# A change to a kernel

A Trainium2 kernel in raw Bass. Each change is traced through the code before it is run; then its result is given, and at the end why.

## The inputs

From the reference program:

~~~python
kernel_name = 'mk_decoder_postln_d4_seqx_r4_60b82e'
~~~

The reference program's inputs, by name, type and shape:

~~~text
x: float32 [8, 100, 256]
ctx_1024: float32 [8, 361, 256]
mask_SxS_bc0: bool [100, 100]
mask_Bx1xSxS2_ik0: int32 [8, 1, 100, 361]
L0_attn_Wq: float32 [256, 256]
L0_attn_Wk: float32 [256, 256]
L0_attn_Wv: float32 [256, 256]
L0_attn_Wo: float32 [256, 256]
L0_xattn_Wq: float32 [256, 256]
L0_xattn_bq: float32 [256]
L0_xattn_Wk: float32 [256, 256]
L0_xattn_bk: float32 [256]
L0_xattn_Wv: float32 [256, 256]
L0_xattn_bv: float32 [256]
L0_xattn_Wp: float32 [256, 256]
L0_xattn_bp: float32 [256]
L0_ffn_weight: float32 [256, 256]
L0_ffn_ln_gamma: float32 [256]
L0_ffn_ln_beta: float32 [256]
L1_attn_w_in: float32 [1024, 256]
L1_attn_w_conv: float32 [512, 1, 4]
L1_attn_w_xproj: float32 [96, 512]
L1_attn_w_dt: float32 [512, 64]
L1_attn_b_dt: float32 [512]
L1_attn_A_log: float32 [512, 16]
L1_attn_D: float32 [512]
L1_attn_w_out: float32 [256, 512]
L1_xattn_Wq: float32 [256, 1024]
L1_xattn_bq: float32 [1024]
L1_xattn_Wk: float32 [256, 1024]
L1_xattn_bk: float32 [1024]
L1_xattn_Wv: float32 [256, 1024]
L1_xattn_bv: float32 [1024]
L1_xattn_Wo: float32 [1024, 256]
L1_xattn_bo: float32 [256]
L1_ffn_wq: float32 [256, 256]
L1_ffn_wk: float32 [256, 256]
L1_ffn_wv: float32 [256, 256]
L1_ffn_wp: float32 [256, 256]
L1_ffn_wo: float32 [256, 256]
L1_ffn_ln1_g: float32 [256]
L1_ffn_ln1_b: float32 [256]
L1_ffn_ln2_g: float32 [256]
L1_ffn_ln2_b: float32 [256]
L1_ffn_sel_w: float32 [256, 32]
L1_ffn_keys: float32 [32, 256, 128]
L1_ffn_values: float32 [32, 128, 256]
L2_attn_norm_w: float32 [256]
L2_attn_Wq: float32 [256, 256]
L2_attn_Wk: float32 [256, 256]
L2_attn_Wv: float32 [256, 256]
L2_attn_Wbeta: float32 [8, 256]
L2_attn_bbeta: float32 [8]
L2_attn_Wig: float32 [8, 256]
L2_attn_big: float32 [8]
L2_attn_Wog: float32 [8, 256]
L2_attn_bog: float32 [8]
L2_attn_Wout: float32 [256, 256]
L2_attn_bout: float32 [256]
L2_xattn_Wq: float32 [256, 256]
L2_xattn_Wk: float32 [256, 256]
L2_xattn_Wv: float32 [256, 256]
L2_xattn_hist_W: float32 [256, 512]
L2_xattn_hist_b: float32 [512]
L2_xattn_hist_ln_g: float32 [512]
L2_xattn_hist_ln_b: float32 [512]
L2_xattn_ctx_W1: float32 [512, 128]
L2_xattn_ctx_b1: float32 [128]
L2_xattn_ctx_W2: float32 [128, 1]
L2_xattn_ctx_b2: float32 [1]
L2_xattn_kg_W1: float32 [512, 256]
L2_xattn_kg_b1: float32 [256]
L2_xattn_kg_ln_g: float32 [256]
L2_xattn_kg_ln_b: float32 [256]
L2_xattn_kg_W2: float32 [256, 144]
L2_xattn_kg_b2: float32 [144]
L2_xattn_proj_W: float32 [256, 256]
L2_xattn_proj_b: float32 [256]
L2_ffn_gate_w: float32 [15, 256]
L2_ffn_fc1_w: float32 [15, 512, 256]
L2_ffn_fc1_b: float32 [15, 512]
L2_ffn_geglu_mult: float32 [15, 256]
L2_ffn_fc2_w: float32 [15, 256, 256]
L2_ffn_fc2_b: float32 [15, 256]
L2_ffn_s_fc1_w: float32 [1024, 256]
L2_ffn_s_fc1_b: float32 [1024]
L2_ffn_s_geglu_mult: float32 [512]
L2_ffn_s_fc2_w: float32 [256, 512]
L2_ffn_s_fc2_b: float32 [256]
L3_attn_wqk: float32 [256, 256]
L3_attn_wov: float32 [256, 256]
L3_xattn_W_q: float32 [256, 256]
L3_xattn_W_k: float32 [256, 256]
L3_xattn_W_v: float32 [256, 256]
L3_xattn_W_o: float32 [256, 256]
L3_ffn_g_shared: float32 [256]
L3_ffn_W1_s: float32 [2, 256, 1024]
L3_ffn_b1_s: float32 [2, 1024]
L3_ffn_W2_s: float32 [2, 1024, 256]
L3_ffn_b2_s: float32 [2, 256]
L3_ffn_g_routed: float32 [256]
L3_ffn_W1_r: float32 [8, 256, 1024]
L3_ffn_b1_r: float32 [8, 1024]
L3_ffn_W2_r: float32 [8, 1024, 256]
L3_ffn_b2_r: float32 [8, 256]
L3_ffn_centroids: float32 [256, 8]
~~~

## The kernel

This version passes the check below. Parts that the changes do not touch are left out, as marked.

~~~python
from collections import namedtuple
from contextlib import ExitStack, contextmanager
import numpy as np
import concourse.bass as bass
import concourse.mybir as mybir
F32 = mybir.dt.float32
F32R = mybir.dt.float32r
I32 = mybir.dt.int32
U8 = mybir.dt.uint8
ALU = mybir.AluOpType
ACT = mybir.ActivationFunctionType
AX = mybir.AxisListType
B, S, D = 8, 100, 256
# ... lines 14 to 16 left out
TOK = B * S
# ... lines 18 to 21 left out
TURN = 4
TAP_PITCH = S + 2
# ... lines 24 to 30 left out
def turns_of(nc, n):
    if n == 1:
        yield 0
# ... lines 34 to 47 stand in the diff
    steps = 1 if bias is None else 2
    dve.wait_ge(s.y_ready, j + 1)
    dve.tensor_tensor(st.resid[:, j, :], y, x_b, ALU.add).then_inc(s.resid_ready, 1)
    if bias is not None:
# ... lines 52 to 55 left out
def norm_stats_vector(dve, st, s, j=0):
# ... lines 57 to 59 left out
def normalise_vector(dve, st, s, j=0, gain=None, shift=None):
# ... lines 61 to 71 left out
def rstd_pool(pool, st, s, j=0, eps=1e-5):
# ... lines 73 to 76 left out
def store_pool(pool, st, s, x_b, j=0):
    pool.wait_ge(s.xnew_ready, j + 1)
    pool.tensor_copy(x_b, st.xnew[:, j, :]).then_inc(s.x_stored, 1)
def turn_tensor(pe, st, s, bank, j=0):
    pe.wait_ge(s.xnew_ready, j + 1)
    for k in range(KT):
        last = pe.transpose(st.ps[:, bank, k * S:(k + 1) * S], st.xnew[:, j, k * P:(k + 1) * P], st.ident[0:S, 0:S])
    last.then_inc(s.xnew_turned, 1)
def store_scalar(act, st, s, bank, xt_b, j=0):
    act.wait_ge(s.xnew_turned, j + 1)
    act.activation(xt_b, st.ps[:, bank, 0:KT * S].rearrange("p (k t) -> p k t", k=KT), ACT.Copy)
# ... lines 88 to 90 left out
    wide = State()
    wide.ps, wide.ident, wide.minus_half, wide.xnew = st.ps, st.ident, st.minus_half, st.X
    wide.resid = sb("all_resid", [S, B, D])
    wide.stats, wide.meanvar = sb("all_stats", [S, B, 6]), sb("all_meanvar", [S, B, 2])
    wide.vareps, wide.rstd = sb("all_vareps", [S, B]), sb("all_rstd", [S, B])
# ... lines 96 to 103 left out
def attention(nc, st, name, heads, hd, cross, w, bias=None, plus_one=False, mask=None, mask_dram=None,
# ... lines 105 to 151 left out
    with ExitStack() as ctx:
        def sb(n, shape, dt=F32):
            return ctx.enter_context(nc.sbuf_tensor(f"{name}_{n}", shape, dt))
        norm = st if per_turn == TURN else all_batches(nc, ctx, st, f"{name}_heads")
        if norm is not st:
            norm.xnew = sb("xnew", [S, B, D])
# ... lines 158 to 174 left out
        kern_cur = sb("kern_cur", [S, per_turn, heads * 9]) if conv else None
        mask_i = sb("mask_i", [S, 2, KEYS], I32) if mask_dram is not None else None
# ... lines 177 to 194 stand in the diff
                for bank in (0, 1):
                    n = max([place[x] // 2 + 1 for x in items if place[x] % 2 == bank], default=0)
                    if n:
                        eng.wait_ge(side_copied[bank], n)
# ... lines 199 to 232 left out
            def _(pool):
# ... lines 234 to 271 left out
                for n in sorted(table):
# ... lines 273 to 278 left out
                    for x in table[n]:
# ... lines 280 to 285 left out
                        if kind == "y":
# ... lines 287 to 292 stand in the diff
                        tokens(1)
            @block.tensor
# ... lines 295 to 572 left out
def quad_attention(nc, st, name, w, bias=None, plus_one=False, rope=None, mask_dram=None):
# ... lines 574 to 579 left out
    with ExitStack() as ctx:
        def sb(n, shape, dt=F32):
            return ctx.enter_context(nc.sbuf_tensor(f"{name}_{n}", shape, dt))
# ... lines 583 to 595 left out
        mask_i = sb("mask_i", [S, 2, KEYS], I32) if mask_dram is not None else None
        mask_b = sb("mask_b", [S, 2, KEYS]) if mask_dram is not None else None
        s_sb = sb("s_sb", [S, 3, 2, KEYS]) if mask_dram is not None else None
        sems = ["vals_set", "probs_set", "shift_set", "x_biased",
                "q_ready", "q_copied", "k_ready", "k_copied", "v_ready", "v_copied",
# ... lines 601 to 607 stand in the diff
            pair_tile = lambda a: st.ps[0:S, S_BANK + 2 * a:S_BANK + 2 * a + 2, 0:KEYS]
# ... lines 609 to 665 left out
                def _(sp):
                    for j in range(B):
                        if j >= 2:
                            sp.wait_ge(s.mask_ready, j - 1)
                        sp.dma_start(mask_i[:, j % 2, :], mask_dram[j]).then_inc((s.mask_loaded0, s.mask_loaded1)[j % 2], 16)
# ... lines 671 to 990 left out
def self_heads(nc, st, name, w, bias=None, mask=None, conv=None):
    H, HD = 16, 16
    G = PER_QUAD
    T_BANK, O_BANK, SIDE = 4, 6, 7
    HALF = B // 2
    with ExitStack() as ctx:
        def sb(n, shape, dt=F32):
            return ctx.enter_context(nc.sbuf_tensor(f"{name}_{n}", shape, dt))
# ... lines 999 to 1011 left out
        sems = ["vals_set", "kept_set", "x_biased", "q_ready", "q_even_copied", "q_odd_copied", "k_ready", "k_copied", "v_ready", "v_copied",
# ... lines 1013 to 1019 stand in the diff
# ... lines 1020 to 1053 left out
                def _(sp):
                    for j in range(B):
                        if j >= 2:
                            sp.wait_ge(s.conv_ready, G * (j - 1))
                        sp.dma_start(taps[:, j % 2, :], conv.windows(j)).then_inc((s.taps_loaded0, s.taps_loaded1)[j % 2], 16)
# ... lines 1059 to 1074 left out
            def _(pe):
# ... lines 1076 to 1157 left out
                for part in range(KT):
# ... lines 1159 to 1165 stand in the diff
                            project("q", 1, part)
                    if 1 <= j <= B:
                        turn(G * j - 2)
# ... lines 1169 to 1179 left out
                    if j < B:
                        if conv:
                            convolve(G * j + 2)
                        turn(G * j)
                    if j + 1 < B:
# ... lines 1185 to 1190 stand in the diff
                        turn(G * j + 1)
# ... lines 1192 to 1348 left out
def wide_heads(nc, st, name, w, bias):
# ... lines 1350 to 1376 left out
    with ExitStack() as ctx:
        def sb(n, shape, dt=F32):
            return ctx.enter_context(nc.sbuf_tensor(f"{name}_{n}", shape, dt))
# ... lines 1380 to 1394 left out
# ... lines 1395 to 1401 stand in the diff
# ... lines 1402 to 1683 left out
def l0_ffn(nc, st, dram):
# ... lines 1685 to 1687 left out
    with ExitStack() as ctx:
        def sb(n, shape, dt=F32):
            return ctx.enter_context(nc.sbuf_tensor(f"l0f_{n}", shape, dt))
# ... lines 1691 to 1695 left out
        absmax, gmax = sb("absmax", [S, 1]), sb("gmax", [S, 4])
# ... lines 1697 to 1703 stand in the diff
                pool.wait_ge(s.mv_done, B)
# ... lines 1705 to 1710 left out
            def _(pe):
                pe.wait_ge(s.ones_set, 1)
                pe.wait_ge(s.wabs_ready, 1)
                pe.matmul(st.ps[:, 0, 0:1], ones[:], wabs[:], start=True, stop=True).then_inc(s.wsum_ready, 1)
            @block.vector
            def _(dve):
# ... lines 1717 to 1747 left out
                dve.wait_ge(s.g_step, 2)
                dve.tensor_scalar(gmax[:, 2:3], gmax[:, 1:2], QB, None, ALU.mult).then_inc(s.g_step, 1)
                dve.wait_ge(s.g_step, 3)
                dve.tensor_scalar(xq[:], xq[:], gmax[:, 2:3], QB - EPS, ALU.mult, ALU.min).then_inc(s.xq_done, 1)
# ... lines 1752 to 1758 stand in the diff
                    rstd_pool(pool, wide, s, j)
# ... lines 1760 to 1773 left out
            def _(act):
                for j in range(B):
                    act.wait_ge(s.xq_turned, j + 1)
                    act.activation(xqT[:, j], st.ps[:, j, 0:KT * S].rearrange("p (k t) -> p k t", k=KT), ACT.Copy).then_inc(s.xqT_ready, 1)
                for j in range(B):
                    store_scalar(act, wide, s, j, st.XT[:, :, j, :], j)
# ... lines 1780 to 1788 left out
def l1_attn(nc, st, dram):
# ... lines 1790 to 1799 left out
    with ExitStack() as ctx:
        def sb(n, shape, dt=F32):
            return ctx.enter_context(nc.sbuf_tensor(f"l1a_{n}", shape, dt))
# ... lines 1803 to 1806 left out
        with ExitStack() as ctx2:
            def sb2(n, shape, dt=F32):
                return ctx2.enter_context(nc.sbuf_tensor(f"l1a_{n}", shape, dt))
            hpad = sb2("hpad", [P, M, B, pad + S])
            vraw, ev, lg = (sb2(n, [P, M, TOK]) for n in ("vraw", "ev", "lg"))
# ... lines 1812 to 1823 stand in the diff
# ... lines 1824 to 1905 left out
        with ExitStack() as ctx2:
            def sb2(n, shape):
                return ctx2.enter_context(nc.sbuf_tensor(f"l1a_{n}", shape, F32))
# ... lines 1909 to 1922 left out
# ... lines 1923 to 1929 stand in the diff
                    i, m = divmod(rest, M)
                    return j, i, m, n // M
                def wait_rows(eng, g):
                    eng.wait_ge(rows_loaded[g % RING], 16 * (g // RING + 1))
# ... lines 1934 to 2010 left out
                def _(pe):
                    for n in range(steps):
                        j, i, m, g = step(n)
                        pe.wait_ge(*((s.zc_pool, pool_before(n) + 1) if on_pool(n) else (s.zc_dve, dve_before(n) + 1)))
                        if j == 1 and i == 0:
# ... lines 2016 to 2022 stand in the diff
                    rstd_pool(pool, wide, s, j)
            @block.tensor
            def _(pe):
                for j in range(B):
                    for k in range(M):
                        last = pe.matmul(st.ps[0:S, j, 0:D], gate[:, k, j * S:(j + 1) * S], w_out[:, k, :], start=(k == 0), stop=(k == M - 1))
                    last.then_inc(s.y_ready, 1)
                for j in range(B):
                    turn_tensor(pe, wide, s, j, j)
            @block.scalar
            def _(act):
                for j in range(B):
                    store_scalar(act, wide, s, j, st.XT[:, :, j, :], j)
            @block.vector
            def _(dve):
                all_norms_vector(dve, wide, s, lambda j: norm_sum_vector(dve, wide, s, st.ps[0:S, j, 0:D], st.X[:, j, :], None, j))
GATE_SEMS = ["logits_ready", "score_ready", "score_step", "top_ready", "picked_ready", "left_ready", "gate_step",
             "gate_ready", "gate_turned", "gateT_stored", "first_loaded"]
class Gate:
    def __init__(self, nc, ctx, name, experts, top, ones_in_front, ones_behind, turns_per_gate=1):
        def sb(n, shape):
            return ctx.enter_context(nc.sbuf_tensor(f"{name}_{n}", shape, F32))
# ... lines 2045 to 2047 left out
        self.scores = sb("scores", [S, B, experts + self.marks])
# ... lines 2049 to 2053 left out
        self.dram = nc.dram_tensor(f"{name}_gates", (self.width, turns_per_gate, TOK), F32).ap()
# ... lines 2055 to 2089 left out
    def __init__(self, nc, ctx, name, unit_cols, dram_w):
        self.cols, self.dram = unit_cols, dram_w
        self.slots = [ctx.enter_context(nc.sbuf_tensor(f"{name}_landing{i}", [P, unit_cols], F32)) for i in range(2)]
# ... lines 2093 to 2095 left out
def experts(nc, st, name, kind, units, weights_in, gate, gate_row, inputs, b2):
# ... lines 2097 to 2105 left out
    with ExitStack() as ctx:
        def sb(n, shape, dt=F32):
            return ctx.enter_context(nc.sbuf_tensor(f"{name}_{n}", shape, dt))
# ... lines 2109 to 2116 left out
        hg_high, hg_low = sb("hg_high", [P, 2, TOK]), sb("hg_low", [P, 2, TOK])
# ... lines 2118 to 2124 stand in the diff
                return part[sl][:, k * up * P + m * P:k * up * P + (m + 1) * P]
# ... lines 2126 to 2170 left out
                def _(pool):
                    for n, (_, x) in enumerate(inputs[1:], 1):
                        pool.wait_ge(s.x_cut, n + 1)
                        pool.wait_ge(s.x_split, n)
                        pool.tensor_tensor(x_low[n][:].bitcast(F32R), x, x_high[n][:], ALU.subtract).then_inc(s.x_split, 1)
# ... lines 2176 to 2261 left out
            def _(dve):
# ... lines 2263 to 2299 left out
                run(dve, body)
# ... lines 2301 to 2311 stand in the diff
                    rstd_pool(pool, wide, s, j)
            @block.tensor
            def _(pe):
                for j in range(B):
# ... lines 2316 to 2327 stand in the diff
def l2_ffn(nc, st, dram):
    E, TOP, EPS = 15, 3, 1e-20
    with ExitStack() as ctx:
        sb = lambda n, shape: ctx.enter_context(nc.sbuf_tensor(f"l2f_{n}", shape, F32))
        st.yT = sb("yT", [P, KT, TOK])
# ... lines 2333 to 2339 stand in the diff
            @block.gpsimd
            def _(pool):
                gate.pool_marks(pool, s)
            @block.tensor
            def _(pe):
                gate.tensor_logits(pe, st, s, st.XT, st.w["f8gate"].rearrange("p (k e) -> p k e", k=KT))
                gate.tensor_turn(pe, st, s)
            @block.scalar
            def _(act):
                act.wait_ge(s.score_step, 2)
                act.activation(raw[:], raw[:], ACT.Exp).then_inc(s.exp_done, 1)
                gate.scalar_store(act, st, s)
# ... lines 2352 to 2377 left out
def l3_ffn(nc, st, dram):
    E, TOP, EPS = 8, 2, float(np.finfo(np.float32).eps)
    with ExitStack() as ctx:
        sb = lambda n, shape: ctx.enter_context(nc.sbuf_tensor(f"l3f_{n}", shape, F32))
        st.yT = sb("yT", [P, KT, TOK])
# ... lines 2383 to 2389 stand in the diff
            @block.gpsimd
            def _(pool):
                gate.pool_marks(pool, s)
            @block.tensor
            def _(pe):
                gate.tensor_logits(pe, st, s, st.XT, st.w["f11gate"].rearrange("p (k e) -> p k e", k=KT))
                gate.tensor_turn(pe, st, s)
            @block.scalar
            def _(act):
                act.wait_ge(s.logits_ready, 1)
                act.wait_ge(s.marks_set, 1)
                act.activation(gate.scores[:, :, 0:E], gate.logits(st), ACT.Sigmoid).then_inc(s.score_ready, 1)
                gate.scalar_store(act, st, s)
            @block.vector
            def _(dve):
                out, scores, left = gate.vector_pick(dve, s)
# ... lines 2406 to 2408 left out
                dve.tensor_tensor(out, scores, left, ALU.subtract).then_inc(s.gate_step, 1)
                dve.wait_ge(s.gate_step, 3)
                dve.tensor_tensor(out, out, gate.wide(gate.rtotal), ALU.mult).then_inc(s.gate_ready, 1)
# ... lines 2412 to 2418 stand in the diff
                        pool.wait_ge(s.sq_ready, j + 1)
                        pool.tensor_scalar(ms[:, j:j + 1], ss[:, j:j + 1], 1.0 / D, EPS, ALU.mult, ALU.add).then_inc(s.ms_ready, 1)
                        pool.wait_ge(s.ms_ready, j + 1)
                        pool.tensor_tensor(rrms[:, j:j + 1], ms[:, j:j + 1], st.minus_half[0:S, :], ALU.pow).then_inc(s.rms_ready, 1)
                @block.tensor
                def _(pe):
                    for j in range(B):
                        pe.wait_ge(s.xn_ready, j + 1)
                        for k in range(KT):
                            last = pe.transpose(st.ps[:, j, k * S:(k + 1) * S], xn[:, j, k * P:(k + 1) * P], st.ident[0:S, 0:S])
                        last.then_inc(s.xn_turned, 1)
# ... lines 2430 to 2438 left out
                def _(dve):
# ... lines 2440 to 2442 left out
                    for j in range(B):
                        x_b = st.X[:, j, :]
                        dve.wait_ge(s.rms_ready, j + 1)
                        dve.tensor_scalar(xn[:, j, :], x_b, rrms[:, j:j + 1], None, ALU.mult).then_inc(s.xn_ready, 1)
                        dve.wait_ge(s.xn_ready, j + 1)
                        dve.tensor_tensor(x_b, x_b, x_b, ALU.add).then_inc(s.twice_done, 1)
# ... lines 2449 to 2455 stand in the diff
# ... lines 2456 to 2460 left out
    with ExitStack() as ctx:
        sb = lambda n, shape: ctx.enter_context(nc.sbuf_tensor(f"l1f_{n}", shape, F32))
        st.yT = sb("yT", [P, KT, TOK])
        x2T = sb("x2T", [P, KT, B, S])
        with ExitStack() as ctx2:
            sb2 = lambda n, shape: ctx2.enter_context(nc.sbuf_tensor(f"l1f_{n}", shape, F32))
            x1T = sb2("x1T", [P, KT, B, S])
            with ExitStack() as ctx3:
# ... lines 2469 to 2473 left out
# ... lines 2474 to 2480 stand in the diff
                            for j in range(B):
                                rstd_pool(pool, wide, s, j)
                        @block.vector
                        def _(dve):
                            for j in range(B + NORM_LAG):
                                if j < B:
                                    norm_stats_vector(dve, wide, s, j)
                                if j >= NORM_LAG:
                                    normalise_vector(dve, wide, s, j - NORM_LAG, st.w["f5g1"][0:S, :], st.w["f5s1"][0:S, :])
# ... lines 2490 to 2505 left out
                        def _(act):
                            act.wait_ge(s.p_ready, 1)
                            act.activation(pT[:], st.ps[:, 0:KT, 0:REL], ACT.Copy).then_inc(s.p_done, 1)
                            for j in range(B):
                                act.wait_ge(s.xnew_turned, j + 1)
                                act.activation(x1T[:, :, j, :], tile(j), ACT.Copy).then_inc(s.x1_stored, 1)
                            for j in range(B):
# ... lines 2513 to 2519 stand in the diff
                        eng.wait_ge(s.bd_ready, n + 1)
                        if j >= 2:
                            eng.wait_ge((s.bd_stored0, s.bd_stored1)[j % 2], 32 * (j // 2))
# ... lines 2523 to 2536 left out
                    def _(dve):
                        for n in range(0, TURN * pairs, 2):
                            copy_bd(dve, n)
# ... lines 2540 to 2552 left out
                    def _(act):
                        for n in range(1, TURN * pairs, 2):
                            copy_bd(act, n)
# ... lines 2556 to 2570 left out
            w = weights(st, "f5")
# ... lines 2572 to 2578 stand in the diff
            @block.gpsimd
            def _(pool):
                gate.pool_marks(pool, s)
            @block.tensor
            def _(pe):
                gate.tensor_logits(pe, st, s, x2T, st.w["f5sel"].rearrange("p (k e) -> p k e", k=KT))
                gate.tensor_turn(pe, st, s)
            @block.scalar
            def _(act):
                act.wait_ge(s.logits_ready, 1)
                act.wait_ge(s.marks_set, 1)
                act.activation(gate.scores[:, :, 0:E], gate.logits(st), ACT.Sigmoid).then_inc(s.score_ready, 1)
                gate.scalar_store(act, st, s)
            @block.vector
            def _(dve):
                out, scores, left = gate.vector_pick(dve, s)
                dve.tensor_tensor(out, scores, left, ALU.subtract).then_inc(s.gate_ready, 1)
# ... lines 2596 to 2598 left out
def l2_attn(nc, st, dram):
# ... lines 2600 to 2608 left out
    with ExitStack() as ctx:
        def sb(n, shape):
            return ctx.enter_context(nc.sbuf_tensor(f"l2a_{n}", shape, F32))
# ... lines 2612 to 2615 left out
        vg = sb("vg", [S, TURN, VG])
# ... lines 2617 to 2630 stand in the diff
            @block.gpsimd
            def _(pool):
                for j in js:
                    pool.wait_ge(s.sq_ready, j + 1)
# ... lines 2635 to 2767 left out
def l2_xattn(nc, st, dram):
# ... lines 2769 to 2778 left out
    with ExitStack() as ctx:
        sb = lambda n, shape, dt=F32: ctx.enter_context(nc.sbuf_tensor(f"l2x_{n}", shape, dt))
        keep, mask_add = sb("keep", [S, S]), sb("mask_add", [S, S])
        with ExitStack() as ctx2:
# ... lines 2783 to 2790 left out
            hist_rows = sb2("hist_rows", [P, 3 * C])
# ... lines 2792 to 2798 stand in the diff
                    sp.wait_ge(s.zeros_set, 1)
                    sp.dma_start(scratch.rearrange("b l -> (b l)").rearrange("(p n) -> p n", p=ZERO_ROWS), zeros[:]).then_inc(s.zeros_stored, 16)
                    sp.wait_ge(s.zeros_stored, 16)
                    sp.wait_ge(s.hist_rows_loaded, 16)
                @block.gpsimd
                def _(pool):
                    pool.memset(zeros[:], 0.0).then_inc(s.zeros_set, 1)
                    pool.memset(hmv[:], 1.0).then_inc(s.buffers_set, 1)
                    pool.memset(pcol[:], 0.0).then_inc(s.buffers_set, 1)
            sems = ["cur_ready", "eh_ready", "eh_biased", "stats_done", "mv_done", "var_done", "hrstd_done", "eh_step", "eh_normed", "eh_done",
# ... lines 2809 to 2813 left out
# ... lines 2814 to 2820 stand in the diff
                def _(pool):
                    for j in js:
                        pool.tensor_copy(ctx_cur[:, j], st.ctxT[:, turn * TURN + j, :, :]).then_inc(s.cur_ready, 1)
                    for n, (pair, t) in enumerate(steps):
# ... lines 2825 to 2931 left out
# ... lines 2932 to 2938 stand in the diff
                    sp.dma_start(m_u8[:], dram["self_mask"]).then_inc(s.mask_loaded, 16)
                    sp.wait_ge(s.kern8_done, 1)
                    sp.dma_start(tap_rows, kern8[:].rearrange("b h (c r) -> b (h c) r", r=3)).then_inc(s.taps_stored, 16)
                    sp.wait_ge(s.taps_stored, 16)
                @block.gpsimd
                def _(pool):
                    pool.wait_ge(s.kp_step, 3)
                    pool.tensor_scalar(kvar[:], kmv[:, 1:2], EPS, None, ALU.add).then_inc(s.kvar_done, 1)
                    pool.wait_ge(s.kvar_done, 1)
                    pool.tensor_tensor(krstd[:], kvar[:], st.minus_half[0:B, :], ALU.pow).then_inc(s.krstd_done, 1)
# ... lines 2949 to 2962 left out
                def _(act):
                    act.wait_ge(s.kp_normed, 1)
                    act.activation(kp[:], kp[:], ACT.Gelu).then_inc(s.kp_done, 1)
                    act.wait_ge(s.kp_turned, 1)
                    act.activation(kpT[:], st.ps[:, 1, 0:KT * B].rearrange("p (k b) -> p k b", k=KT), ACT.Copy).then_inc(s.kpT_done, 1)
                    act.wait_ge(s.kern_step, 3)
                    act.activation(kern8[:], kern8[:], ACT.Exp).then_inc(s.kern_exp, 1)
# ... lines 2970 to 3048 left out
    keys, values = a["L1_ffn_keys"], a["L1_ffn_values"]
    first = tile_rows(np.concatenate([keys[0::2], keys[1::2]], -1))
# ... lines 3051 to 3135 left out
def program(nc, dram, out, stages):
    plan = pack_plan()
    st = State()
    with ExitStack() as ctx:
        def sb(n, shape, dt=F32):
            return ctx.enter_context(nc.sbuf_tensor(n, shape, dt))
        st.X = sb("X", [S, B, D])
        st.XT = sb("XT", [P, KT, B, S])
        st.ctxT = sb("ctxT", [P, B, KT, KEYS])
        st.ps = ctx.enter_context(nc.psum_tensor("ps", [P, 8, BANK], F32))
        st.resid, st.xnew = sb("resid", [S, TURN, D]), sb("xnew", [S, TURN, D])
        st.stats, st.meanvar = sb("stats", [S, TURN, 6]), sb("meanvar", [S, TURN, 2])
        st.vareps, st.rstd = sb("vareps", [S, TURN]), sb("rstd", [S, TURN])
        st.minus_half = sb("minus_half", [P, 1])
        st.tables = sb("tables_sb", [P, sum(n for _, n in TABLES)])
        ends = np.cumsum([n for _, n in TABLES])
        st.ident, st.causal, st.causal_high, heads16, heads64, st.quarter16, st.minus_quarter16 = (st.tables[:, int(end) - n:int(end)] for (_, n), end in zip(TABLES, ends))
        st.head_mask = {16: heads16, 64: heads64}
        st.w = {}
        size = [max([sum(n for _, n, _ in plan[i]) for i in stages if i % 2 == r] + [1]) for r in range(2)]
        region = [sb(f"weights{r}", [P, size[r]]) for r in range(2)]
        packs = {}
        for i in stages:
            at = 0
            for n, c, _ in plan[i]:
                st.w[n] = region[i % 2][:, at:at + c]
# ... lines 3162 to 3196 stand in the diff
def l0_attn(nc, st, dram):
    self_heads(nc, st, "l0a", weights(st, "a0"), mask=st.causal_high[0:S, :])
def l0_xattn(nc, st, dram):
# ... lines 3200 to 3204 left out
def l3_xattn(nc, st, dram):
    view = lambda n: st.w[n].rearrange("p (k n) -> p k n", k=KT)
    rope = Rotation(cos=st.w["a10cos"], sin=st.w["a10sin"], q=view("a10rq"), swap=st.w["a10swap"])
# ... lines 3208 to 3214 stand in the diff
    return {"q": bq, "k": st.w[prefix + "bk"], "v": st.w[prefix + "bv"], "o": st.w[prefix + "bo"]}
def l3_attn(nc, st, dram):
    attention(nc, st, "l3a", 1, 256, False, weights(st, "a9"), mask=st.causal[0:S, :], per_turn=B)
STAGES = {0: l0_attn, 1: l0_xattn, 2: l0_ffn, 3: l1_attn, 4: l1_xattn, 5: l1_ffn, 6: l2_attn, 7: l2_xattn, 8: l2_ffn, 9: l3_attn, 10: l3_xattn, 11: l3_ffn}
def build(nc, arrays, stages=range(12)):
    dram = {n: nc.dram_tensor(n, v.shape, mybir.dt.from_np(v.dtype), kind="ExternalInput").ap() for n, v in arrays.items()}
# ... lines 3221 to 3229 left out
~~~

## The check

Each version is built for the chip and then run in the instruction-level simulator with its race detector on. The run must end, and the outputs must be finite and agree with the reference within bounds. A version can fail by a data race, a semaphore race, a deadlock, NaN or inf, wrong values, a read of memory that it has not written, or a refusal by the build. The simulator fills memory that was never written with NaN and refuses most reads of bytes that still belong to an earlier tile.

## Change 1, to the kernel above

~~~diff
--- before.py
+++ after.py
@@ -34,14 +34,37 @@
     else:
         with nc.Fori(0, n) as turn:
             yield turn
+SET, LAST = 70, 11
+class SemaphoreSets:
+    def __init__(self, nc):
+        free = [nc.alloc_semaphore(name=f"set{i}") for i in range(2 * SET)]
+        self.numbers = [[h.num for h in free[i * SET:(i + 1) * SET]] for i in range(2)]
+        for h in free:
+            nc.release_semaphore(h)
+        self.turn = 0
+        self.used = [0, 0]
+    def zero(self, nc, i):
+        if self.used[i]:
+            first = self.numbers[i][0]
+            nc.gpsimd.sem_clear(range(first, first + self.used[i]))
+            self.used[i] = 0
+SETS = []
 @contextmanager
-def stage_sems(nc, names):
+def stage_sems(nc, names, looped=False):
+    sets = SETS[-1]
+    mine, other = sets.turn, 1 - sets.turn
+    if not looped:
+        sets.zero(nc, other)
+    assert len(names) <= SET, len(names)
     with ExitStack() as ctx:
-        handles = {n: ctx.enter_context(nc.semaphore(n)) for n in names}
+        handles = {n: ctx.enter_context(nc.semaphore(n, num=sets.numbers[mine][i])) for i, n in enumerate(names)}
         yield namedtuple("Semaphores", handles)(**handles)
-        for h in handles.values():
-            nc.gpsimd.sem_clear(h)
-        nc.all_engine_barrier()
+    sets.used[mine] = len(names)
+    if looped:
+        sets.zero(nc, mine)
+        nc.all_engine_barrier(sem_only=True)
+    else:
+        sets.turn = other
 NORM_SEMS = ["y_ready", "resid_ready", "stats_ready", "meanvar_ready", "vareps_ready", "rstd_ready",
              "xnew_ready", "xnew_turned", "x_stored", "affine_step"]
 def norm_sum_vector(dve, st, s, y, x_b, bias, j=0):
@@ -177,18 +200,19 @@
         mask_b = sb("mask_b", [S, 2, KEYS]) if mask_dram is not None else None
         rq_sb = sb("rq_sb", [P, 2, nf, S]) if rope else None
         rk_sb = sb("rk_sb", [P, 2, nf, nk]) if rope else None
-        with stage_sems(nc, ["buffers_cleared"]) as s, nc.Block() as block:
+        with stage_sems(nc, ["buffers_cleared"]) as s, nc.Block(no_gpsimd_drain=True) as block:
             @block.gpsimd
             def _(pool):
                 pool.memset(probs[:], 0.0).then_inc(s.buffers_cleared, 1)
                 pool.memset(vals[:], 0.0).then_inc(s.buffers_cleared, 1)
                 if conv:
                     pool.memset(sm[:], 0.0).then_inc(s.buffers_cleared, 1)
+                pool.wait_ge(s.buffers_cleared, 3 if conv else 2)
         sems = ["xcur_ready", "ctx_ready", "kern_ready", "side_ready", "side_copied0", "side_copied1", "q_rotated", "k_rotated", "rope_step",
                 "q_spread", "scores_ready", "masked_ready", "max_ready", "exp_done", "probs_turned", "probsT_ready", "values_done",
                 "rsum_ready", "rinv_ready", "o_ready", "mask_loaded", "mask_ready", "bd_loaded", "first_tap", "tap_done", "sm_ready",
                 "pool_tap", "rows_dve", "summed", "x_summed", "bias_added"]
-        with turns_of(nc, B // per_turn) as turn, stage_sems(nc, sems + NORM_SEMS) as s, nc.Block() as block:
+        with turns_of(nc, B // per_turn) as turn, stage_sems(nc, sems + NORM_SEMS, looped=B > per_turn) as s, nc.Block(no_gpsimd_drain=True) as block:
             batch = lambda j: turn * per_turn + j
             side_copied = [s.side_copied0, s.side_copied1]
             def wait_copied(eng, items):
@@ -287,6 +311,8 @@
                             rstd_pool(pool, norm, s, j)
                             if inner:
                                 pool.tensor_tensor(x_b(j), norm.resid[:, j, :], x_b(j), ALU.add).then_inc(s.x_summed, 1)
+                                if j == per_turn - 1:
+                                    pool.wait_ge(s.x_summed, j + 1)
                         if kind == "norm" and not inner:
                             store_pool(pool, norm, s, x_b(j), j)
                     if n == -1:
@@ -601,7 +627,7 @@
                 "scores_ready", "max_ready", "exp_done", "turned", "even_copied", "odd_copied", "values_done",
                 "sums_ready", "inv_ready", "inv_widened", "inv_spread", "inv_copied", "o_ready", "y_added",
                 "rk_ready", "rk_copied", "rope_step", "rq_ready", "q_cos", "q_sin", "q_sum", "mask_loaded0", "mask_loaded1", "mask_ready", "masked_ready"]
-        with stage_sems(nc, sems + NORM_SEMS) as s, nc.Block() as block:
+        with stage_sems(nc, sems + NORM_SEMS) as s, nc.Block(no_gpsimd_drain=True) as block:
             x_b = lambda j: st.X[:, j, :]
             head = lambda n, r: 8 * (n % QUADS // 2) + 2 * r + n % 2
             score_bank = lambda r: st.ps[0:S, S_BANK + r, 0:KEYS]
@@ -1013,7 +1039,7 @@
                 "scores_ready", "masked_ready", "exp_done", "turned", "even_copied", "odd_copied", "values_done",
                 "inv_ready", "inv_widened", "inv_spread", "inv_copied", "o_ready", "y_added",
                 "kept_ready", "conv_ready", "taps_loaded0", "taps_loaded1"]
-        with stage_sems(nc, sems + NORM_SEMS) as s, nc.Block() as block:
+        with stage_sems(nc, sems + NORM_SEMS) as s, nc.Block(no_gpsimd_drain=True) as block:
             x_b = lambda j: st.X[:, j, :]
             head = lambda r, n: 8 * (n // 2) + 2 * r + n % 2
             score_bank = lambda r: st.ps[0:S, r, 0:G * S].rearrange("q (n k) -> q n k", n=G)
@@ -1159,7 +1185,7 @@
                     project("q", 0, part)
                 project("v", 0, 0)
                 for j in range(B + 2):
-                    if j < B:
+                    if j == 0 or conv and j < B:
                         scores(j)
                     if j == 0:
                         for part in range(KT):
@@ -1185,6 +1211,8 @@
                         on_the_side("v", j + 1)
                     if j < KT:
                         on_the_side("k", 1, j)
+                    if not conv and j + 1 < B:
+                        scores(j + 1)
                     if j < B:
                         if conv:
                             convolve(G * j + 3)
@@ -1395,7 +1423,7 @@
         sems = ["probs_set", "bias_made", "bias_ready", "x_biased", "q_ready", "q_copied", "k_ready", "k_copied", "v_ready", "v_copied",
                 "scores_ready", "max_ready", "exp_done", "turned", "even_copied", "odd_copied", "values_done", "o_copied",
                 "inv_ready", "inv_widened", "inv_spread", "o_ready", "y_added", "spare_set", "k_high_set", "k_low_set", "v_high_set", "v_low_set", "x_high_set", "x_low_set"]
-        with stage_sems(nc, sems + NORM_SEMS) as s, nc.Block() as block:
+        with stage_sems(nc, sems + NORM_SEMS) as s, nc.Block(no_gpsimd_drain=True) as block:
             x_b = lambda j: st.X[:, j, :]
             pair_tile = st.ps[0:S, 0:2, 0:KEYS]
             turned_tile = lambda i: st.ps[0:KROWS, T_BANK + i, 0:T * S]
@@ -1697,7 +1725,7 @@
         xqT = sb("xqT", [P, B, KT, S])
         with stage_sems(nc, ["ones_set", "wabs_ready", "wsum_ready", "beta_step", "stats_done", "mv_done",
                              "vareps_done", "rstd_done", "norm_done", "affine_done", "absmax_ready", "gmax_ready",
-                             "g_step", "xq_done", "wq_step"]) as s, nc.Block() as block:
+                             "g_step", "xq_done", "wq_step"]) as s, nc.Block(no_gpsimd_drain=True) as block:
             @block.gpsimd
             def _(pool):
                 pool.memset(ones[:], 1.0).then_inc(s.ones_set, 1)
@@ -1752,7 +1780,7 @@
                 dve.wait_ge(s.xq_done, 1)
                 dve.tensor_scalar(xq[:], xq[:], -QB + EPS, None, ALU.max).then_inc(s.xq_done, 1)
         wide = all_batches(nc, ctx, st, "l0f")
-        with stage_sems(nc, ["xq_turned", "xqT_ready"] + NORM_SEMS) as s, nc.Block() as block:
+        with stage_sems(nc, ["xq_turned", "xqT_ready"] + NORM_SEMS) as s, nc.Block(no_gpsimd_drain=True) as block:
             @block.gpsimd
             def _(pool):
                 for j in range(B):
@@ -1812,12 +1840,13 @@
             er = sb2("er", [P, M, TOK])
             with stage_sems(nc, ["hpad_zero", "proj_ready", "hs_raw", "gate_done", "conv_step", "hs_done", "xdbl_ready",
                                  "xdbl_done", "dt_ready", "v_done", "abs_done", "exp_done", "log_done", "sp_step",
-                                 "delta_done", "a_done", "a_negative"]) as s, nc.Block() as block:
+                                 "delta_done", "a_done", "a_negative"]) as s, nc.Block(no_gpsimd_drain=True) as block:
                 @block.gpsimd
                 def _(pool):
                     pool.memset(hpad[:], 0.0).then_inc(s.hpad_zero, 1)
                     pool.wait_ge(s.a_done, 1)
                     pool.tensor_scalar(st.w["m_alog"], st.w["m_alog"], -1.0, None, ALU.mult).then_inc(s.a_negative, 1)
+                    pool.wait_ge(s.a_negative, 1)
                 @block.tensor
                 def _(pe):
                     for m in range(2 * M):
@@ -1923,7 +1952,7 @@
             z = lambda n: z_sb[:, pool_before(n) % 2, :] if on_pool(n) else st.ps[:, 6 + dve_before(n) % 2, 0:HALF]
             row_sems = [f"rows_loaded{r}" for r in range(RING)]
             with stage_sems(nc, ["rows_stored", "dx_ready", "da_ready", "da_reset", "dbx_ready", "scan_done",
-                                 "zc_dve", "zc_pool", "sum_done", "skip_done", "tile_done"] + row_sems) as s, nc.Block() as block:
+                                 "zc_dve", "zc_pool", "sum_done", "skip_done", "tile_done"] + row_sems) as s, nc.Block(no_gpsimd_drain=True) as block:
                 rows_loaded = [s.rows_loaded0, s.rows_loaded1, s.rows_loaded2, s.rows_loaded3]
                 def step(n):
                     j, rest = divmod(n, per_half)
@@ -2016,7 +2045,7 @@
                             pe.wait_ge(s.skip_done, m + 1)
                         pe.matmul(y_bank(m), st.ident, zc[:, n % DONE, :], start=(i == 0), stop=(i == NS - 1)).then_inc(s.sum_done, 1)
         wide = all_batches(nc, ctx, st, "l1a")
-        with stage_sems(nc, NORM_SEMS) as s, nc.Block() as block:
+        with stage_sems(nc, NORM_SEMS) as s, nc.Block(no_gpsimd_drain=True) as block:
             @block.gpsimd
             def _(pool):
                 for j in range(B):
@@ -2118,7 +2147,7 @@
         sems = ["gates_stored", "weights_loaded0", "weights_loaded1", "gates_loaded0", "gates_loaded1", "biases_copied", "w1_cut", "w2_cut",
                 "w1_split", "w2_split", "x_cut", "x_split", "g_ready", "h_ready", "gelu_done", "prod_done", "hg_gated", "hg_cut", "hg_ready",
                 "y_done", "y_copied"]
-        with stage_sems(nc, sems) as s, nc.Block() as block:
+        with stage_sems(nc, sems) as s, nc.Block(no_gpsimd_drain=True) as block:
             weights_loaded, gates_loaded = [s.weights_loaded0, s.weights_loaded1], [s.gates_loaded0, s.gates_loaded1]
             gate_rows = gate.dram.rearrange("e r t -> (e r) t").rearrange("(u g) t -> u g t", g=n_gates)
             def w1(part, sl, k, m):
@@ -2301,11 +2330,11 @@
                 dve.wait_ge(s.y_done, 2 * units)
                 for m in range(2):
                     dve.tensor_copy(halves(yT, m), st.ps[:, 2 * m:2 * m + 2, 0:HALF]).then_inc(s.y_copied, 1)
-def experts_tail(nc, st, name):
+def experts_tail(nc, st, name, out=None):
     with ExitStack() as ctx:
         wide = all_batches(nc, ctx, st, name)
         y = st.yT[:].rearrange("p m (b t) -> p m b t", b=B)
-        with stage_sems(nc, NORM_SEMS) as s, nc.Block() as block:
+        with stage_sems(nc, NORM_SEMS) as s, nc.Block(no_gpsimd_drain=True) as block:
             @block.gpsimd
             def _(pool):
                 for j in range(B):
@@ -2316,12 +2345,21 @@
                     for m in range(KT):
                         last = pe.transpose(st.ps[0:S, j, m * P:(m + 1) * P], y[:, m, j, :], st.ident)
                     last.then_inc(s.y_ready, 1)
-                for j in range(B):
-                    turn_tensor(pe, wide, s, j, j)
-            @block.scalar
-            def _(act):
-                for j in range(B):
-                    store_scalar(act, wide, s, j, st.XT[:, :, j, :], j)
+                if out is None:
+                    for j in range(B):
+                        turn_tensor(pe, wide, s, j, j)
+            if out is None:
+                @block.scalar
+                def _(act):
+                    for j in range(B):
+                        store_scalar(act, wide, s, j, st.XT[:, :, j, :], j)
+            else:
+                @block.sync
+                def _(sp):
+                    for j in range(B):
+                        sp.wait_ge(s.xnew_ready, j + 1)
+                        sp.dma_start(out[j], wide.xnew[:, j, :]).then_inc(st.x_out, 16)
+                    sp.wait_ge(st.x_out, 16 * B)
             @block.vector
             def _(dve):
                 all_norms_vector(dve, wide, s, lambda j: norm_sum_vector(dve, wide, s, st.ps[0:S, j, 0:D], st.X[:, j, :], None, j))
@@ -2333,7 +2371,7 @@
         raw, expsum, rexpsum = sb("raw", [S, B, E]), sb("expsum", [S, B]), sb("rexpsum", [S, B])
         gate = Gate(nc, ctx, "l2f", E, TOP, 0, 2)
         landing = Landing(nc, ctx, "l2f", KT * 4 * P + 2 * D + 6, dram["l2_ffn_units"])
-        with stage_sems(nc, GATE_SEMS + ["marks_set", "exp_done"]) as s, nc.Block() as block:
+        with stage_sems(nc, GATE_SEMS + ["marks_set", "exp_done"]) as s, nc.Block(no_gpsimd_drain=True) as block:
             @block.sync
             def _(sp):
                 landing.sync_first(sp, s)
@@ -2383,7 +2421,7 @@
         xs, xr = sb("xs", [P, KT, B, S]), sb("xr", [P, KT, B, S])
         gate = Gate(nc, ctx, "l3f", E, TOP, 2, 0, turns_per_gate=2)
         landing = Landing(nc, ctx, "l3f", KT * 2 * P + 2 * D + 2, dram["l3_ffn_units"])
-        with stage_sems(nc, GATE_SEMS + ["marks_set"]) as s, nc.Block() as block:
+        with stage_sems(nc, GATE_SEMS + ["marks_set"]) as s, nc.Block(no_gpsimd_drain=True) as block:
             @block.sync
             def _(sp):
                 landing.sync_first(sp, s)
@@ -2412,7 +2450,7 @@
         with ExitStack() as ctx2:
             sb2 = lambda n, shape: ctx2.enter_context(nc.sbuf_tensor(f"l3f_{n}", shape, F32))
             xn, ss, ms, rrms = sb2("xn", [S, B, D]), sb2("ss", [S, B]), sb2("ms", [S, B]), sb2("rrms", [S, B])
-            with stage_sems(nc, ["sq_ready", "ms_ready", "rms_ready", "xn_ready", "xn_turned", "xs_done", "twice_done"]) as s, nc.Block() as block:
+            with stage_sems(nc, ["sq_ready", "ms_ready", "rms_ready", "xn_ready", "xn_turned", "xs_done", "twice_done"]) as s, nc.Block(no_gpsimd_drain=True) as block:
                 @block.gpsimd
                 def _(pool):
                     for j in range(B):
@@ -2449,7 +2487,7 @@
         flat = lambda t: t[:].rearrange("p k b t -> p k (b t)")
         experts(nc, st, "l3f", "gelu", 40, landing, gate,
                 lambda i, sl: i, [(0, flat(xs)), (8, flat(xr))], st.w["f11b2"])
-        experts_tail(nc, st, "l3f")
+        experts_tail(nc, st, "l3f", st.out)
 def l1_ffn(nc, st, dram):
     E, TOP, H = 32, 4, 16
     REL = 2 * S - 1
@@ -2474,7 +2512,7 @@
                 with ExitStack() as ctx4:
                     wide = all_batches(nc, ctx4, st, "l1f_first")
                     wide.resid, wide.xnew = st.X, wide.resid
-                    with stage_sems(nc, NORM_SEMS + ["p_ready", "p_done", "x1_stored", "q_ready", "q_copied"]) as s, nc.Block() as block:
+                    with stage_sems(nc, NORM_SEMS + ["p_ready", "p_done", "x1_stored", "q_ready", "q_copied"]) as s, nc.Block(no_gpsimd_drain=True) as block:
                         tile = lambda j: st.ps[:, j, 0:KT * S].rearrange("p (k t) -> p k t", k=KT)
                         @block.gpsimd
                         def _(pool):
@@ -2513,7 +2551,7 @@
                                 act.wait_ge(s.q_ready, j + 1)
                                 act.activation(q1[:, j], tile(j), ACT.Copy, scale=0.25).then_inc(s.q_copied, 1)
                 with nc.Fori(0, B // TURN) as turn, stage_sems(nc, ["q_spread", "bd_ready", "bd_copied0", "bd_copied1", "bd_stored0",
-                                                                    "bd_stored1"]) as s, nc.Block() as block:
+                                                                    "bd_stored1"], looped=True) as s, nc.Block() as block:
                     pairs = H // 2
                     def copy_bd(eng, n):
                         j, g = divmod(n, pairs)
@@ -2572,7 +2610,7 @@
             attention(nc, st, "l1f", H, 16, False, w, xT=x1T, inner=InnerNorm(st.w["f5g2"][0:S, :], st.w["f5s2"][0:S, :], x2T), bd=skewed, per_turn=B)
         gate = Gate(nc, ctx, "l1f", E, TOP, 0, 0)
         landing = Landing(nc, ctx, "l1f", KT * 2 * P + 2 * D, dram["l1_ffn_units"])
-        with stage_sems(nc, GATE_SEMS + ["marks_set"]) as s, nc.Block() as block:
+        with stage_sems(nc, GATE_SEMS + ["marks_set"]) as s, nc.Block(no_gpsimd_drain=True) as block:
             @block.sync
             def _(sp):
                 landing.sync_first(sp, s)
@@ -2617,14 +2655,14 @@
         beta_pad = sb("beta_pad", [P, TURN, S])
         entries, decay = sb("entries", [S, TURN, H, S]), sb("decay", [S, TURN, H, S])
         o_sb, oT = sb("o_sb", [S, TURN, D]), sb("oT", [P, TURN, KT, S])
-        with stage_sems(nc, ["first_zero"]) as s, nc.Block() as block:
+        with stage_sems(nc, ["first_zero"]) as s, nc.Block(no_gpsimd_drain=True) as block:
             @block.gpsimd
             def _(pool):
                 pool.memset(beta_pad[:], 0.0).then_inc(s.first_zero, 1)
         sems = ["sq_ready", "ms_ready", "rms_ready", "h_ready", "h_turned", "hT_ready", "vg_ready", "qk_ready", "rqk_ready",
                 "vg_done", "gates_done", "qk_done", "rope_step", "rotated", "q_spread", "beta_turned", "beta_done", "f_ready",
                 "entries_ready", "decay_ready", "scores_ready", "weighed_ready", "heads_done", "o_ready", "o_turned", "oT_ready"]
-        with nc.Fori(0, B // TURN) as turn, stage_sems(nc, sems + NORM_SEMS) as s, nc.Block() as block:
+        with nc.Fori(0, B // TURN) as turn, stage_sems(nc, sems + NORM_SEMS, looped=True) as s, nc.Block() as block:
             x_b = lambda j: st.X[:, turn * TURN + j, :]
             tiles = lambda bank, n: st.ps[:, bank, 0:n * S].rearrange("p (m t) -> p m t", m=n)
             wide = lambda t, n: t.unsqueeze(1).to_broadcast([P, n, S])
@@ -2792,7 +2830,7 @@
             ZERO_ROWS = 100
             zeros = sb2("zeros", [ZERO_ROWS, B * LINE // ZERO_ROWS])
             hb, hg, hs = (hist_rows[:, i * C:(i + 1) * C] for i in range(3))
-            with stage_sems(nc, ["buffers_set", "hist_rows_loaded", "zeros_set", "zeros_stored"]) as s, nc.Block() as block:
+            with stage_sems(nc, ["buffers_set", "hist_rows_loaded", "zeros_set", "zeros_stored"]) as s, nc.Block(no_gpsimd_drain=True) as block:
                 @block.sync
                 def _(sp):
                     sp.dma_start(hist_rows[:], dram["hist_rows"]).then_inc(s.hist_rows_loaded, 16)
@@ -2814,7 +2852,7 @@
             steps = [(pair, t) for pair in pairs for t in range(NT)]
             tiles = [(j, t) for pair, t in steps for j in pair]
             turns = [(c, j) for pair in pairs for c in range(CT) for j in pair]
-            with nc.Fori(0, B // TURN) as turn, stage_sems(nc, sems) as s, nc.Block() as block:
+            with nc.Fori(0, B // TURN) as turn, stage_sems(nc, sems, looped=True) as s, nc.Block() as block:
                 bank = lambda j, i: 2 * j + i % 2
                 part = lambda j, t: eh[0:rows[t], j, t, :]
                 @block.gpsimd
@@ -2932,7 +2970,7 @@
             m_u8 = ctx2.enter_context(nc.sbuf_tensor("l2x_m_u8", [S, 2, S], U8))
             sems = ["k1_ready", "kp_step", "kvar_done", "krstd_done", "kp_normed", "kp_done", "kp_turned", "kpT_done", "k2_ready", "kern_step",
                     "kern_exp", "kern8_done", "taps_stored", "mask_loaded", "rows_loaded", "keep_done"]
-            with stage_sems(nc, sems) as s, nc.Block() as block:
+            with stage_sems(nc, sems) as s, nc.Block(no_gpsimd_drain=True) as block:
                 @block.sync
                 def _(sp):
                     sp.dma_start(net_rows[:], dram["kernel_net_rows"]).then_inc(s.rows_loaded, 16)
@@ -3162,35 +3200,39 @@
                 at += c
             packs[i] = region[i % 2][:, 0:at]
         start_loaded = ctx.enter_context(nc.semaphore("start_loaded"))
+        ctx_loaded = ctx.enter_context(nc.semaphore("ctx_loaded"))
         half_set = ctx.enter_context(nc.semaphore("half_set"))
         pack_loaded = {i: ctx.enter_context(nc.semaphore(f"pack{i}_loaded")) for i in packs}
-        x_out = ctx.enter_context(nc.semaphore("x_out"))
-        with nc.Block() as block:
+        st.x_out, st.out = ctx.enter_context(nc.semaphore("x_out")), out
+        SETS.append(SemaphoreSets(nc))
+        with nc.Block(no_gpsimd_drain=True) as block:
             @block.sync
             def _(sp):
+                sp.dma_start(st.XT[:], dram["x_features"]).then_inc(start_loaded, 16)
+                sp.dma_start(packs[stages[0]], dram[f"pack{stages[0]}"]).then_inc(pack_loaded[stages[0]], 16)
+                sp.dma_start(st.tables[:], dram["tables"]).then_inc(start_loaded, 16)
                 sp.dma_start(st.X[:], dram["x_tokens"]).then_inc(start_loaded, 16)
-                sp.dma_start(st.XT[:], dram["x_features"]).then_inc(start_loaded, 16)
-                sp.dma_start(st.tables[:], dram["tables"]).then_inc(start_loaded, 16)
-                sp.dma_start(packs[stages[0]], dram[f"pack{stages[0]}"]).then_inc(pack_loaded[stages[0]], 16)
-                sp.dma_start(st.ctxT[:], dram["ctx_features"]).then_inc(start_loaded, 16)
-                sp.wait_ge(start_loaded, 64)
+                sp.dma_start(st.ctxT[:], dram["ctx_features"]).then_inc(ctx_loaded, 16)
+                sp.wait_ge(start_loaded, 48)
             @block.gpsimd
             def _(pool):
                 pool.memset(st.minus_half[:], -0.5).then_inc(half_set, 1)
         for n, i in enumerate(stages):
-            with nc.Block() as block:
-                @block.sync
-                def _(sp, n=n, i=i):
-                    if n + 1 < len(stages):
-                        nxt = stages[n + 1]
-                        sp.dma_start(packs[nxt], dram[f"pack{nxt}"]).then_inc(pack_loaded[nxt], 16)
-                    sp.wait_ge(pack_loaded[i], 16)
+            if n + 1 < len(stages):
+                nxt = stages[n + 1]
+                nc.sync.dma_start(packs[nxt], dram[f"pack{nxt}"]).then_inc(pack_loaded[nxt], 16)
+            for eng in (nc.tensor, nc.vector, nc.scalar, nc.gpsimd):
+                eng.wait_ge(pack_loaded[i], 16)
+                if n == min(1, len(stages) - 1):
+                    eng.wait_ge(ctx_loaded, 16)
+                if n == 0:
+                    eng.wait_ge(half_set, 1)
             STAGES[i](nc, st, dram)
-        with nc.Block() as block:
-            @block.sync
-            def _(sp):
-                sp.dma_start(out.rearrange("b t d -> t b d"), st.X[:]).then_inc(x_out, 16)
-                sp.wait_ge(x_out, 16)
+        if stages[-1] != LAST:
+            for j in range(B):
+                nc.sync.dma_start(out[j], st.X[:, j, :]).then_inc(st.x_out, 16)
+            nc.sync.wait_ge(st.x_out, 16 * B)
+        SETS.pop()
 def weights(st, prefix):
     view = lambda n: st.w[prefix + n].rearrange("p (k n) -> p k n", k=KT) if prefix + n in st.w else None
     return Attention(q=view("q"), k=view("k"), v=view("v"), o=st.w[prefix + "o"].rearrange("p (m n) -> p m n", n=D))
@@ -3208,7 +3250,7 @@
     quad_attention(nc, st, "l3x", weights(st, "a10"), rope=rope, mask_dram=dram["key_mask"])
 def scaled_query_bias(nc, st, prefix, scale):
     bq = st.w[prefix + "bq"]
-    with stage_sems(nc, ["bias_scaled"]) as s, nc.Block() as block:
+    with stage_sems(nc, ["bias_scaled"]) as s, nc.Block(no_gpsimd_drain=True) as block:
         @block.vector
         def _(dve):
             dve.tensor_scalar(bq, bq, scale, None, ALU.mult).then_inc(s.bias_scaled, 1)
~~~

### Trace

1. The diff, in order.
- `SemaphoreSets`: two fixed sets of 70 numbers. `stage_sems` takes names from set `mine`. When not looped it clears the other set on entry and flips; when looped it clears `mine` at the end of each trip, then runs a `sem_only` barrier.
- `attention`: pool waits on `buffers_cleared` and on the last `x_summed`; `looped=B > per_turn`; blocks without the gpsimd drain.
- `quad_attention`, `wide_heads`, `l0_ffn`, experts, gates and others: `no_gpsimd_drain=True`.
- `self_heads`: for no conv, `scores(j + 1)` moves ahead of `turn(G*j + 1)` (banks 0 to 3).
- `l1_attn`: pool waits on `a_negative`.
- `experts_tail`: with `out`, no turning and no XT store; SP sends `wide.xnew[:, j, :]` to `out[j]`, counting `st.x_out`.
- `l2_attn`, `l2_xattn`, `l1_ffn` loops: `looped=True`, block drain kept.
- `program`: load order changed, `ctx_loaded` added, pack loads issued outside blocks, four engines wait on packs, output copy only when the last stage is not 11.

2. Semaphore numbers. 140 are reserved and released, beside 12 packs, `start_loaded`, `ctx_loaded`, `half_set` and `x_out`: 156 in all. The Trainium skill gives 256 per core. The largest lists printed are about 30 to 50 names plus the 10 of `NORM_SEMS`. `attention` has 32 + 10 = 42. The assertion holds for it, and `self_heads` and `quad_attention` stay near 50. The clear takes `range(first, first + used)`, so the numbers must ascend; how the allocator hands them out is not printed.

3. Alternation of sets, by hand. Stage A: mine 0, other 1, nothing used; at exit used[0] = len, turn = 1. Stage B: mine 1; pool clears set 0 before B's block. B touches only set 1. Stage C: mine 0, reached after B's closing barrier, which pool meets only after its clear. Is a wait of A still pending at the clear? Each engine passed A's block end first. This closes for the waits. For increments by pool itself, the missing drain matters and step 5 takes it.

4. Looped stages. Say P (not looped) used set 0, so turn = 1 and set 1 was cleared at P's entry. The loop takes set 1. On each trip the block ends, `sets.zero(nc, mine)` clears set 1, and the barrier precedes the next trip's first increment. After two trips used[1] = 0, turn is still 1 and used[0] is still P's count. The next plain stage takes set 1 and clears set 0 at entry. The stage after it takes set 0, behind a block end. Does the trace-time `used` go wrong in the loop? The clear is emitted once in the body and runs on every trip. This is consistent.

5. Blocks without the drain. Which pool instructions could still be writing at the block's end?
- `probs`, `vals`, `sm`: two or three increments on `buffers_cleared`, and pool waits for `3 if conv else 2`. Closed.
- `st.w["m_alog"]`: `pool.wait_ge(s.a_negative, 1)`. Closed.
- `x_summed`: the last j waits for j + 1 = per_turn. The earlier increments count towards the same value, so all are in.
- `rstd_pool`: its result feeds the vector normalisation, whose `xnew_ready` is waited on by PE or SP. Closed through the data.
- `rms_ready` is waited on by vector at each j; `kvar_done` by pool. The printed lines show no wait on `krstd_done`; its consumer is in omitted lines.
- `minus_half`: four engines wait on `half_set` at n = 0.

6. Two memset blocks have no closing wait: `beta_pad` (`first_zero`) and `hmv`, `pcol` (`buffers_set`). Could the following block touch `beta_pad` while the memset runs? `beta_pad`'s next users sit inside `nc.Fori(0, B // TURN)`. No printed line shows whether entering the loop drains the engines, nor whether the body waits on something of pool's. The semaphore `first_zero` is not visible to the second `stage_sems`. This stays open as a possible race. The waits that were added stand where a straight block follows; these two blocks precede a loop.

7. `store_pool` is the other candidate: `tensor_copy(x_b, ...).then_inc(s.x_stored, 1)` ends the pool stream of a non-inner `attention`. If nothing waits on `x_stored`, the clear of the set is unordered with the increment. The waits on `x_stored` would be in the omitted lines of `attention` or the norm helpers. Nothing printed shows its absence. It stays open.

8. `self_heads` without conv. Before: the PE order was turn(4j), ..., turn(4j+1), scores(j+1), turn(4j+2). Now it is turn(4j), side work, scores(j+1), turn(4j+1). Scores for j = 1 overwrite banks 0 to 3, so they must wait until batch 0's scores have been read out of them. Can that finish with only turn(0) done? The waits of that read and of `scores` are in omitted lines. Undecided. The operands: scores(1) needs q and k of batch 1. `project("q", 1, part)` runs at j = 0 ahead of it, and k's second half is projected at j = 0 and 1, before scores(4) at j = 3. At j = 7, j + 1 = 8 is excluded, so each of 0 to 7 is scored once.

9. `experts_tail` with `out`. `all_batches` sets `wide.xnew = st.X`, shape [100, 8, 256]. SP waits `xnew_ready >= j + 1` and moves [100, 256] to `out[j]`, matching the former `b t d` layout. The eight DMAs add 16 each; the only wait is 16 * 8 = 128, the full total, so the Trainium skill's warning about intermediate counts on shared semaphores (DMA page) does not bite. XT is not needed after stage 11. No wait on `xnew_turned` remains in that form, since both the turning and its reader are gone.

10. `program`. `start_loaded` gets XT, tables and X: 48, the full count of that semaphore, and SP waits 48 before the block's end. Pack 0 is awaited by four engines. `ctxT` is first needed by `l0_xattn` at n = 1, where `ctx_loaded` is waited on. Pack i + 1 goes to the region of pack i - 1 after stage i - 1's last block end, and that pack's load was itself awaited by the engines before that stage. SP issues no compute and reads no pack in the printed lines. The final branch is skipped for stage 11, so `out` is written once. Block drains and pack waits therefore cover weights, tables and X.

11. Space: no buffer is added. The new waits name semaphores in their own lists. `sem_clear` sits on the pool queue as before.

12. Weighing. The set scheme, the output path and the load order close. Three places left open rest on omitted lines: the reordered scores (a possible deadlock), the memsets ahead of a loop, and `x_stored`. The added waits on `buffers_cleared`, `x_summed` and `a_negative` cover the printed pool tails that no consumer visibly waits on in straight code. The riskiest new access that closes is the send of `wide.xnew[:, j, :]`, closed by `sp.wait_ge(s.xnew_ready, j + 1)`. No certain fault was found. The forecast is a pass, with a data race on an undrained pool write as the next likeliest outcome.

Verdict before the run: it passes the check (chance of passing: 66 in 100).

### Result

The version failed with a semaphore race.

~~~text
SemaphoreRace: Pool (I-19237) clears semaphore 225:x_stored from 8 to 0 but is not ordered after these increments of it, which may then land after it:
  Pool (I-18755) (incremented it to 7)
  Pool (I-18757) (incremented it to 8)
~~~

## Trying a fix

Step 7 found it: Pool (I-19237) clears semaphore 225, `x_stored`, unordered after Pool's own increments to 7 (I-18755) and 8 (I-18757) from `store_pool`. Pool must wait for each copy there, covering every caller. Step 6's `first_zero` and `buffers_set` tails need the same wait.

~~~diff
--- before.py
+++ after.py
@@ -101,4 +101,5 @@
     pool.wait_ge(s.xnew_ready, j + 1)
     pool.tensor_copy(x_b, st.xnew[:, j, :]).then_inc(s.x_stored, 1)
+    pool.wait_ge(s.x_stored, j + 1)
 def turn_tensor(pe, st, s, bank, j=0):
     pe.wait_ge(s.xnew_ready, j + 1)
@@ -2660,4 +2661,5 @@
             def _(pool):
                 pool.memset(beta_pad[:], 0.0).then_inc(s.first_zero, 1)
+                pool.wait_ge(s.first_zero, 1)
         sems = ["sq_ready", "ms_ready", "rms_ready", "h_ready", "h_turned", "hT_ready", "vg_ready", "qk_ready", "rqk_ready",
                 "vg_done", "gates_done", "qk_done", "rope_step", "rotated", "q_spread", "beta_turned", "beta_done", "f_ready",
@@ -2844,4 +2846,5 @@
                     pool.memset(hmv[:], 1.0).then_inc(s.buffers_set, 1)
                     pool.memset(pcol[:], 0.0).then_inc(s.buffers_set, 1)
+                    pool.wait_ge(s.buffers_set, 2)
             sems = ["cur_ready", "eh_ready", "eh_biased", "stats_done", "mv_done", "var_done", "hrstd_done", "eh_step", "eh_normed", "eh_done",
                     "turned", "ehT_done", "g1_ready", "g1_done", "aw_ready", "aw_shifted", "aw_max", "aw_exp", "aw_inverse",
~~~

After copy j the count is j + 1, in straight stages and in each cleared trip, so Pool passes only when its own write has landed, and the clear follows. The waits need nothing from another engine once the copy has issued, so they bring no cycle. The two memset waits use the printed totals 1 and 2. What remains is another undrained Pool tail in left-out lines, or the reordered scores of `self_heads`. A pass is likelier than not. Chance of passing: 80 in 100.

The patched version passed the check.

The run confirms that the Pool waits close the reported race; the patched version was not run on a chip. It cures that fault with more order than needed: `store_pool` now waits after each copy, where one wait for the full count after the last copy would cover the clear. "Step 6's `first_zero` and `buffers_set` tails need the same wait" is unproven.

## Why change 1 failed

The rule comes from the message: a clear must be ordered after all increments made before it, and sharing Pool's queue does not order it after those of Pool's own `tensor_copy`. Before the change, the plain `nc.Block()` drained Pool ahead of the clear. The message does not name the stage. The count of 8 fits any stage that stores all eight batches under one set of semaphores, and some callers of `store_pool` stand in left-out lines.

A chip is exposed too. The Trainium skill's PSUM page says sequencer instructions wait only for dispatch, and its GPSIMD page says completion holds back only what waits on the semaphore. A late increment could leave a count.

The trace in hindsight. Step 7 had the place and left it open with "Nothing printed shows its absence". The printed tail made the absence likely for Pool: after `store_pool(pool, norm, s, x_b(j), j)` come only `if n == -1:`, `tokens(1)` and `@block.tensor`. The hunk adds a wait for the `x_summed` sibling and none for `x_stored`. Only another engine's wait, or a Pool wait in a later pass of the table loop or inside `tokens`, could be hidden. Step 3 deferred Pool's own increments to step 5, whose list omits `x_stored`, and step 12 then claimed that the added waits cover the printed Pool tails that no consumer visibly waits on, which step 7 contradicts. Its claim that the set scheme closes is false for the same reason. The last sentence of step 10 counts on block drains for `X`, but most blocks no longer drain Pool, whose `store_pool` writes `x_b`.

Step 2 miscounts: the `attention` list has 31 names, so 31 + 10 = 41, not 42. The printed list of `self_heads` has 27 names, so 37 in all and not near 50, and that of `quad_attention` has 35, so 45 in all. The assertion still holds.

The moved `scores(j + 1)` of step 8 stands unchanged in the patched version, so the check finds no fault in it. The memsets of step 6 gained waits there, and the message named neither. Step 6's contrast holds here, where both calls of `attention` pass `per_turn=B`: the `buffers_cleared` wait in `attention` would also stand ahead of a loop if `B // per_turn` were above 1.

To carry over. When a block loses its Pool drain and a Pool `sem_clear` follows, list the last incrementing Pool instruction on every branch and find what orders it before the clear: a drain, or a wait for its full count, by Pool or by an engine that Pool syncs with before the clear. A wait added on one branch (`x_summed`) is a cue to check its sibling (`x_stored`).
